# State-space kernel generation: output matmuls deferred into the next loop iteration, with load and output semaphores split

A Trainium2 kernel in raw Bass, reviewed for correctness before it was run.

## The reference

~~~python
import numpy as np
import jax
import jax.numpy as jnp
def _softmax(x, axis=-1):
    return jax.nn.softmax(x, axis=axis)
def _gelu(x):
    return jax.nn.gelu(x, approximate=True)
def _silu(x):
    return jax.nn.silu(x)
def _sigmoid(x):
    return jax.nn.sigmoid(x)
def _layernorm(x, axis=-1, eps=1e-05):
    m = jnp.mean(x, axis=axis, keepdims=True)
    v = jnp.var(x, axis=axis, keepdims=True)
    return (x - m) / jnp.sqrt(v + eps)
def _scatter_add(tgt, idx, src, axis=0):
    return tgt.at[idx].add(src)
def _segment_sum(src, seg, n):
    return jax.ops.segment_sum(src, seg, n)
kernel_name = 'mk_early_fusion_d1_tok_img2048_r4_7557e0'
def setup_inputs(seed: int=0):
    np.random.seed(seed)
    _w = jnp.asarray
    def _rec_inputs():
        import jax
        import jax.numpy as jnp
        _rk = jax.random.key(seed)
        x = -0.0043416 + 0.998921 * jax.random.normal(jax.random.fold_in(_rk, 1), (64, 64, 64, 2), jnp.float32)
        txt = 0.000243251 + 0.0342838 * jax.random.normal(jax.random.fold_in(_rk, 2), (64, 77, 512), jnp.float32)
        return (x, txt)
    x, txt = _rec_inputs()
    def _L0_tok_setup():
        import jax, jax.numpy as jnp
        import numpy as np
        H, N, CH = (64, 64, 1)
        def _r2c(x):
            return x[..., 0] + 1j * x[..., 1]
        def _bilinear(dt, Ac, Bc):
            n = Ac.shape[-1]
            I = jnp.eye(n, dtype=Ac.dtype)
            half = (dt.astype(Ac.real.dtype) / 2)[:, None]
            A_back = I - half * Ac
            A_fwd = I + half * Ac
            dB = dt.astype(Ac.dtype) * jnp.linalg.solve(A_back, Bc[..., None])[..., 0]
            dA = jnp.linalg.solve(A_back, A_fwd)
            return (dA, dB)
        def _krylov(L, dA, dB):
            x = dB[..., None]
            A_ = dA
            while x.shape[-1] < L:
                x = jnp.concatenate([x, jnp.einsum('hnm,hml->hnl', A_, x)], axis=-1)
                A_ = A_ @ A_
            return x[..., :L]
        key = jax.random.key(seed)
        kA, kB, kC, kdt = jax.random.split(key, 4)
        M = jax.random.normal(kA, (H, N, N, 2), dtype=jnp.float32) / np.float32(np.sqrt(N))
        Mc = _r2c(M)
        Ac = 0.5 * (Mc - jnp.conjugate(jnp.swapaxes(Mc, -1, -2))) - 0.5 * jnp.eye(N, dtype=Mc.dtype)
        A = jnp.stack([Ac.real, Ac.imag], axis=-1)
        B = jax.random.normal(kB, (H, N, 2), dtype=jnp.float32)
        C = jax.random.normal(kC, (CH, H, N, 2), dtype=jnp.float32)
        log_dt = jax.random.uniform(kdt, (H, 1), dtype=jnp.float32, minval=np.float32(np.log(0.001)), maxval=np.float32(np.log(0.1)))
        return {'A': A, 'B': B, 'C': C, 'log_dt': log_dt, 'L': 512}
    _L0_tok_all = _L0_tok_setup()
    _L0_tok_in = {k: v for k, v in _L0_tok_all.items() if k in ('A', 'B', 'log_dt')}
    del _L0_tok_all
    def _L0_attn_setup():
        import math
        import jax, jax.numpy as jnp
        import numpy as np
        MODEL_DIM = 512
        N_HEADS = 32
        N_GROUPS = 8
        R = N_HEADS // N_GROUPS
        HEAD_DIM = MODEL_DIM // N_HEADS
        KV_DIM = MODEL_DIM // R
        B, S = (1, 512)
        key = jax.random.key(seed)
        k1, k2, k3 = jax.random.split(key, 3)
        scale = 0.02
        return {'x': jax.random.normal(k1, (B, S, MODEL_DIM), dtype=jnp.float32), 'w_qkv': jax.random.normal(k2, (MODEL_DIM + 2 * KV_DIM, MODEL_DIM), dtype=jnp.float32) * scale, 'b_qkv': jnp.zeros((MODEL_DIM + 2 * KV_DIM,), dtype=jnp.float32), 'w_out': jax.random.normal(k3, (MODEL_DIM, MODEL_DIM), dtype=jnp.float32) * scale, 'b_out': jnp.zeros((MODEL_DIM,), dtype=jnp.float32)}
    _L0_attn_all = _L0_attn_setup()
    _L0_attn_in = {k: v for k, v in _L0_attn_all.items() if k in ('w_qkv', 'b_qkv', 'w_out', 'b_out')}
    del _L0_attn_all
    def _L0_ffn_setup():
        import jax, jax.numpy as jnp
        import numpy as np
        B, S, D_IN, D_OUT = (4, 512, 512, 512)
        EPS = 1e-10
        key = jax.random.key(seed)
        kx, kw, kb = jax.random.split(key, 3)
        x = jax.random.normal(kx, (B, S, D_IN), dtype=jnp.float32)
        weight = jax.random.normal(kw, (D_OUT, D_IN), dtype=jnp.float32) * 0.02
        bias = jax.random.normal(kb, (D_OUT,), dtype=jnp.float32) * 0.02
        return {'x': x, 'weight': weight, 'bias': bias}
    _L0_ffn_all = _L0_ffn_setup()
    _L0_ffn_in = {k: v for k, v in _L0_ffn_all.items() if k in ('weight', 'bias')}
    del _L0_ffn_all
    return {'x': x, 'txt': txt, 'L0_tok_A': _L0_tok_in['A'], 'L0_tok_B': _L0_tok_in['B'], 'L0_tok_log_dt': _L0_tok_in['log_dt'], 'L0_attn_w_qkv': _L0_attn_in['w_qkv'], 'L0_attn_b_qkv': _L0_attn_in['b_qkv'], 'L0_attn_w_out': _L0_attn_in['w_out'], 'L0_attn_b_out': _L0_attn_in['b_out'], 'L0_ffn_weight': _L0_ffn_in['weight'], 'L0_ffn_bias': _L0_ffn_in['bias']}
def reference(x, txt, L0_tok_A, L0_tok_B, L0_tok_log_dt, L0_attn_w_qkv, L0_attn_b_qkv, L0_attn_w_out, L0_attn_b_out, L0_ffn_weight, L0_ffn_bias):
    import jax
    import jax.numpy as jnp
    def _L0_tok_ref(A, B, C, log_dt, L):
        import jax, jax.numpy as jnp
        import numpy as np
        H, N, CH = (64, 64, 1)
        def _r2c(x):
            return x[..., 0] + 1j * x[..., 1]
        def _bilinear(dt, Ac, Bc):
            n = Ac.shape[-1]
            I = jnp.eye(n, dtype=Ac.dtype)
            half = (dt.astype(Ac.real.dtype) / 2)[:, None]
            A_back = I - half * Ac
            A_fwd = I + half * Ac
            dB = dt.astype(Ac.dtype) * jnp.linalg.solve(A_back, Bc[..., None])[..., 0]
            dA = jnp.linalg.solve(A_back, A_fwd)
            return (dA, dB)
        def _krylov(L, dA, dB):
            x = dB[..., None]
            A_ = dA
            while x.shape[-1] < L:
                x = jnp.concatenate([x, jnp.einsum('hnm,hml->hnl', A_, x)], axis=-1)
                A_ = A_ @ A_
            return x[..., :L]
        Ac, Bc, Cc = (_r2c(A), _r2c(B), _r2c(C))
        dt = jnp.exp(log_dt)
        dA, dB = _bilinear(dt, Ac, Bc)
        x = _krylov(L, dA, dB)
        k = jnp.einsum('chn,hnl->chl', Cc, x).real.astype(jnp.float32)
        return k
    def _L0_attn_ref(x, w_qkv, b_qkv, w_out, b_out):
        import math
        import jax, jax.numpy as jnp
        import numpy as np
        MODEL_DIM = 512
        N_HEADS = 32
        N_GROUPS = 8
        R = N_HEADS // N_GROUPS
        HEAD_DIM = MODEL_DIM // N_HEADS
        KV_DIM = MODEL_DIM // R
        B, S = (1, 512)
        Bx, Sx, _ = x.shape
        fused = x @ w_qkv.T + b_qkv
        q = fused[..., :MODEL_DIM]
        k = fused[..., MODEL_DIM:MODEL_DIM + KV_DIM]
        v = fused[..., MODEL_DIM + KV_DIM:]
        q = q.reshape(Bx, Sx, N_GROUPS, R, HEAD_DIM).transpose(0, 2, 3, 1, 4)
        k = k.reshape(Bx, Sx, N_GROUPS, HEAD_DIM).transpose(0, 2, 1, 3)
        v = v.reshape(Bx, Sx, N_GROUPS, HEAD_DIM).transpose(0, 2, 1, 3)
        sim = jnp.einsum('bgrsd,bgtd->bgrst', q, k) / math.sqrt(HEAD_DIM)
        attn = jax.nn.softmax(sim, axis=-1)
        out = jnp.einsum('bgrst,bgtd->bgrsd', attn, v)
        out = out.transpose(0, 3, 1, 2, 4).reshape(Bx, Sx, MODEL_DIM)
        return out @ w_out.T + b_out
    def _L0_ffn_ref(x, weight, bias):
        import jax, jax.numpy as jnp
        import numpy as np
        B, S, D_IN, D_OUT = (4, 512, 512, 512)
        EPS = 1e-10
        scale = jnp.mean(jnp.abs(weight))
        w_t = jnp.clip(jnp.round(weight / (scale + EPS)), -1.0, 1.0)
        w_ste = weight + jax.lax.stop_gradient(w_t * scale - weight)
        return jnp.einsum('bsi,oi->bso', x, w_ste) + bias
    h = _L0_tok_ref(L0_tok_A, L0_tok_B, x, L0_tok_log_dt, 512)
    h = jnp.concatenate([h, txt], axis=1)
    h = h + _L0_attn_ref(_layernorm(h, axis=-1), L0_attn_w_qkv, L0_attn_b_qkv, L0_attn_w_out, L0_attn_b_out)
    h = h + _L0_ffn_ref(_layernorm(h, axis=-1), L0_ffn_weight, L0_ffn_bias)
    return h
_drawn_inputs = setup_inputs
def setup_inputs(seed=0):
    import zlib
    import numpy as np
    out = dict(_drawn_inputs(seed))
    spreads = {'L0_attn_b_qkv': (0.0, 0.1), 'L0_attn_b_out': (0.0, 0.1)}
    factors = {}
    for name, (base, spread) in spreads.items():
        noise = np.random.default_rng([zlib.crc32(name.encode()), seed]).standard_normal(out[name].shape)
        drawn = base * np.exp(spread * noise) if base else spread * noise
        out[name] = jnp.asarray(drawn.astype(out[name].dtype))
    for name, factor in factors.items():
        out[name] = (out[name] * factor).astype(out[name].dtype)
    return out
~~~

## The kernel before

This version passed the check below.

Parts that the change does not touch are left out, as marked.

~~~python
from contextlib import ExitStack
import concourse.bass as bass
import numpy as np
from concourse import mybir
F32 = mybir.dt.float32
F16 = mybir.dt.float16
I32 = mybir.dt.int32
ALU = mybir.AluOpType
ACT = mybir.ActivationFunctionType
AX = mybir.AxisListType
P = 128
B, TK, TT, D = 64, 64, 77, 512
S = TK + TT
NS, L = 64, 512
G, R, HD = 8, 4, 16
KB = D // P
EPS = 1e-5
LN_SCALE = 1024.0
PAIRS = B // 2
TILE = 94
NT = 2 * S // TILE
REM = S - P
MROWS = 96
NEG = -32768.0
DOUBLINGS = 6
SQUARINGS = 8
HC = 4
def sliding(nc, ctx):
    def sb(name, shape, dt):
        return ctx.enter_context(nc.sbuf_tensor(name, shape, dt))
    def pb(name, shape, dt=F32):
        return ctx.enter_context(nc.psum_tensor(name, shape, dt))
    def sem(name):
        return ctx.enter_context(nc.semaphore(name))
    return sb, pb, sem
def constants_and_weights(nc, T, wq_t, bqk_t, bv_row, wo_t, b_out, wf_t, b_ffn):
    with ExitStack() as ctx:
        sb, pb, sem = sliding(nc, ctx)
        wq = sb("wq_raw", [P, KB, 6 * P], F32)
# ... lines 40 to 46 left out
        sc = sb("w_scalars", [P, 16], F32)
        loaded = sem("w_loaded")
        consts = sem("w_consts")
        reduced = sem("w_reduced_ready")
        total = sem("w_total_ready")
        chain = sem("w_scalar_step")
        hi_ready = sem("w_hi_ready")
        with nc.Block() as block:
            @block.sync
            def _(sp):
                sp.dma_start(wq[:], wq_t.rearrange("(m p) c -> p m c", p=P)).then_inc(loaded, 16)
                sp.dma_start(wo[:], wo_t).then_inc(loaded, 16)
                sp.dma_start(wf[:], wf_t.rearrange("(m p) o -> p m o", p=P)).then_inc(loaded, 16)
                sp.dma_start(bqk[:], bqk_t).then_inc(loaded, 16)
                sp.dma_start(bv[:], bv_row.partition_broadcast(P)).then_inc(loaded, 16)
                sp.dma_start(T.bo[:], b_out.partition_broadcast(P)).then_inc(loaded, 16)
                sp.dma_start(T.bf[:], b_ffn.partition_broadcast(P)).then_inc(loaded, 16)
                sp.wait_ge(loaded, 16 * 7)
            @block.gpsimd
            def _(pool):
# ... lines 67 to 93 left out
                step(pool.memset(T.ones128[:], 1.0))
                step(pool.memset(T.sign[0:64], 1.0))
                step(pool.memset(T.sign[64:128], -1.0))
                step(pool.memset(T.unit_block[:], 0.0))
                step(pool.tensor_copy(T.unit_block[0:64, :], T.ident[0:64, 0:64]))
# ... lines 99 to 104 left out
                pool.wait_ge(reduced, 4)
                pool.partition_all_reduce(tot[:, 0:2], red[:, 0:2], P, bass.bass_isa.ReduceOp.max).then_inc(total, 1)
                pool.partition_all_reduce(tot[:, 2:3], red[:, 2:3], P, bass.bass_isa.ReduceOp.add).then_inc(total, 1)
                pool.partition_all_reduce(tot[:, 3:4], red[:, 3:4], P, bass.bass_isa.ReduceOp.max).then_inc(total, 1)
            @block.vector
            def _(dve):
                n = [0]
                def step(ins):
                    n[0] += 1
                    ins.then_inc(chain, 1)
                    dve.wait_ge(chain, n[0])
                dve.wait_ge(loaded, 16 * 7)
                dve.tensor_reduce(red[:, 0:1], wq[:], AX.XY, ALU.max, apply_absolute_value=True).then_inc(reduced, 1)
                dve.tensor_reduce(red[:, 1:2], wo[:], AX.XY, ALU.max, apply_absolute_value=True).then_inc(reduced, 1)
                dve.tensor_reduce(red[:, 2:3], wf[:], AX.XY, ALU.add, apply_absolute_value=True).then_inc(reduced, 1)
                step(dve.tensor_reduce(sc[:, 0:1], bqk[:], AX.X, ALU.max, apply_absolute_value=True))
                step(dve.tensor_reduce(sc[:, 1:2], bv[:], AX.X, ALU.max, apply_absolute_value=True))
                dve.tensor_reduce(red[:, 3:4], sc[:, 0:2], AX.X, ALU.max).then_inc(reduced, 1)
                dve.wait_ge(total, 3)
# ... lines 124 to 158 left out
            def _(act):
                act.wait_ge(chain, 9)
                act.activation(T.wq[:, 0].rearrange("p f m c -> p (f m c)"), wq[:].rearrange("p f c -> p (f c)"), ACT.Copy,
                               scale=T.c_wq[:, 0:1]).then_inc(hi_ready, 1)
                act.activation(T.wo[:, 0], wo[:], ACT.Copy, scale=T.c_wo[:, 0:1]).then_inc(hi_ready, 1)
def state_space_kernel(nc, T, hk, c_t, a_t, b_t, log_dt):
    NC_ = 2
    ITERS = NS // (HC * NC_)
    with ExitStack() as ctx:
        sb, pb, sem = sliding(nc, ctx)
        raw = [sb(f"a_raw{c}", [P, 2, HC, NS], F32) for c in range(NC_)]
        craw = [sb(f"c_raw{c}", [P, HC, NS], F32) for c in range(NC_)]
        mh = [sb(f"m_back{c}", [P, HC, P], F32) for c in range(NC_)]
        mt = [sb(f"m_back_t{c}", [P, HC, P], F32) for c in range(NC_)]
# ... lines 173 to 175 left out
        dt_ = [sb(f"step_t{c}", [P, HC, P], F32) for c in range(NC_)]
        nx = [sb(f"step_krylov{c}", [P, HC, P + L], F32) for c in range(NC_)]
        ct = [sb(f"c_t{c}", [P, HC, NS], F32) for c in range(NC_)]
        small = [sb(f"half_steps{c}", [P, 3, HC], F32) for c in range(NC_)]
        al = [sb(f"alpha{c}", [P, 3, HC], F32) for c in range(NC_)]
        ko = [sb(f"k_out{c}", [P, HC // 2, L], F32) for c in range(NC_)]
        bcol = sb("b_columns", [P, NS], F32)
        half = sb("half_step", [P, NS + HC * NC_], F32)
        hb = sb("half_step_b", [P, NS + HC * NC_], F32)
        pa = [pb(f"s_pa{c}", [P, HC, 128]) for c in range(NC_)]
        pq = [pb(f"s_pq{c}", [P, HC, 256]) for c in range(NC_)]
        pk = [pb(f"s_pk{c}", [P, 512]) for c in range(NC_)]
        loaded0 = sem("s_const_loaded")
        const_dve = sem("s_const_dve")
        const_act = sem("s_const_act")
        loaded = [sem(f"s_loaded{c}") for c in range(NC_)]
        stored = [sem(f"s_stored{c}") for c in range(NC_)]
        by_pe = [sem(f"s_by_pe{c}") for c in range(NC_)]
        by_dve = [sem(f"s_by_dve{c}") for c in range(NC_)]
        by_act = [sem(f"s_by_act{c}") for c in range(NC_)]
        small_ready = [sem(f"s_half_steps_ready{c}") for c in range(NC_)]
        by_pool = [sem(f"s_by_pool{c}") for c in range(NC_)]
        PE_EV = (["transposed", "gram", "colsum"] + [f"r{k}" for k in range(DOUBLINGS)] + ["inverse", "x_first"]
                 + [f"step{k}" for k in range(SQUARINGS + 1)] + [f"out{j}" for j in range(HC // 2)])
        DVE_EV = (["al_max", "alpha", "alpha_neg", "residual", "y_first"] + [f"r{k}" for k in range(1, DOUBLINGS)] + ["y_scaled", "d", "d_t", "x_first"]
                  + [f"step{k}" for k in range(SQUARINGS)] + ["x_last", "out0"])
        ACT_EV = (["m_back_t", "abs_gram"] + [f"r{k}" for k in range(DOUBLINGS - 1)] + ["d_t2"]
                  + [f"step{k}" for k in range(SQUARINGS)] + ["x_last", "c_t", "out1"])
        POOL_EV = ["half_a", "m_back"]
        def value(events, it, event):
            return it * len(events) + (events.index(event) + 1)
        def heads(ap):
            return ap.unsqueeze(1).broadcast_to([P, HC, P])
        with nc.Block() as block:
            @block.sync
            def _(sp):
                sp.dma_start(half[:, 0:NS], log_dt.partition_broadcast(P)).then_inc(loaded0, 16)
                sp.dma_start(bcol[:], b_t).then_inc(loaded0, 16)
                for c in range(NC_):
                    sp.sem_inc(stored[c], 1)
                def load_a(it, c):
                    src = a_t[:, :, bass.ds(it * (HC * NC_) + HC * c, HC), :]
                    sp.dma_start(raw[c][0:64], src).then_inc(loaded[c], 16)
                    for part in range(2):
                        sp.dma_start(raw[c][64:128, part:part + 1], src[:, 1 - part:2 - part]).then_inc(loaded[c], 16)
                def load_c(it, c):
                    sp.dma_start(craw[c][:], c_t[:, bass.ds(it * (HC * NC_) + HC * c, HC), :]).then_inc(loaded[c], 16)
                def store(it, c, j):
                    for e in range(2):
                        sp.dma_start(hk[:, bass.ds(it * (HC * NC_) + HC * c + 2 * j + e, 1), :],
                                     ko[c][64 * e:64 * e + 64, j:j + 1, :]).then_inc(stored[c], 16)
                for c in range(NC_):
                    load_a(0, c)
                    load_c(0, c)
                with sp.Fori(0, ITERS - 1) as it:
                    for c in range(NC_):
                        sp.wait_ge(by_pool[c], value(POOL_EV, it, "m_back"))
                        load_a(it + 1, c)
                    for c in range(NC_):
                        sp.wait_ge(by_act[c], value(ACT_EV, it, "c_t"))
                        load_c(it + 1, c)
                    for c in range(NC_):
                        sp.wait_ge(by_dve[c], value(DVE_EV, it, "out0"))
                        store(it, c, 0)
                    for c in range(NC_):
                        sp.wait_ge(by_act[c], value(ACT_EV, it, "out1"))
                        store(it, c, 1)
                for c in range(NC_):
                    sp.wait_ge(by_dve[c], ITERS * len(DVE_EV))
                    store(ITERS - 1, c, 0)
                    sp.wait_ge(by_act[c], ITERS * len(ACT_EV))
                    store(ITERS - 1, c, 1)
                for c in range(NC_):
                    sp.wait_ge(stored[c], 16 * HC * ITERS + 1)
            @block.gpsimd
            def _(pool):
                with pool.Fori(0, ITERS) as it:
                    for c in range(NC_):
                        pool.wait_ge(loaded[c], it * 64 + 64)
                        pool.wait_ge(small_ready[c], it + 1)
                        pool.tensor_tensor(raw[c][:], raw[c][:], small[c][:, 0:2, :].unsqueeze(3).broadcast_to([P, 2, HC, NS]),
                                           ALU.mult).then_inc(by_pool[c], 1)
                        pool.wait_ge(by_pool[c], value(POOL_EV, it, "half_a"))
                        pool.tensor_tensor(mh[c][:].rearrange("p h (t j) -> p t h j", t=2), raw[c][:],
                                           T.ident[:].rearrange("p (t j) -> p t j", t=2).unsqueeze(2).broadcast_to([P, 2, HC, NS]),
                                           ALU.add).then_inc(by_pool[c], 1)
                        pool.wait_ge(by_pool[c], value(POOL_EV, it, "m_back"))
            @block.tensor
            def _(pe):
                with pe.Fori(0, ITERS) as it:
                    def wd(c, e):
                        pe.wait_ge(by_dve[c], value(DVE_EV, it, e))
                    def wa(c, e):
                        pe.wait_ge(by_act[c], value(ACT_EV, it, e))
                    for c in range(NC_):
                        pe.wait_ge(by_pool[c], value(POOL_EV, it, "m_back"))
                        for h in range(HC):
                            ins = pe.transpose(pa[c][:, h, :], mh[c][:, h, :], T.ident[:])
                        ins.then_inc(by_pe[c], 1)
                        for h in range(HC):
                            ins = pe.matmul(pq[c][:, h // 2, 128 * (h % 2):128 * (h % 2) + 128], mh[c][:, h, :], mh[c][:, h, :], start=True, stop=True)
                        ins.then_inc(by_pe[c], 1)
                    for c in range(NC_):
                        wa(c, "abs_gram")
                        pe.matmul(pq[c][:, 2, :], T.ones128[:], tmp[c][:].rearrange("p h j -> p (h j)"),
                                  start=True, stop=True).then_inc(by_pe[c], 1)
                    for k in range(DOUBLINGS):
                        for c in range(NC_):
                            if k == 0:
                                wd(c, "residual")
                                wa(c, "m_back_t")
                            else:
                                wd(c, "y_first" if k == 1 else f"r{k - 1}")
                                wa(c, f"r{k - 1}")
                            for h in range(HC):
                                if k < DOUBLINGS - 1:
                                    ins = pe.matmul(pa[c][:, h, :], rr[c][:, h, :], rr[c][:, h, :], start=True, stop=True)
                                if k > 0:
                                    ins = pe.matmul(pq[c][:, h // 2, 128 * (h % 2):128 * (h % 2) + 128], rr[c][:, h, :], yy[c][:, h, :],
                                                    start=True, stop=True)
                            ins.then_inc(by_pe[c], 1)
                    for c in range(NC_):
                        wd(c, "y_scaled")
                        for h in range(HC):
                            pe.matmul(pa[c][:, h, :], mt[c][:, h, :], yy[c][:, h, :], start=True, stop=True)
                            ins = pe.matmul(pq[c][:, h // 2, 128 * (h % 2):128 * (h % 2) + 128], yy[c][:, h, :], mt[c][:, h, :], start=True, stop=True)
                        ins.then_inc(by_pe[c], 1)
                    for c in range(NC_):
                        wd(c, "d_t")
                        for h in range(HC):
                            ins = pe.matmul(pq[c][:, h, 0:1], dt_[c][:, h, :], small[c][:, 2, h:h + 1], start=True, stop=True)
                        ins.then_inc(by_pe[c], 1)
                    for k in range(SQUARINGS + 1):
                        n = 1 << k
                        for c in range(NC_):
                            if k == 0:
                                wd(c, "x_first")
                            else:
                                wd(c, f"step{k - 1}")
                                wa(c, f"step{k - 1}")
                            for h in range(HC):
                                if k < SQUARINGS:
                                    pe.matmul(pa[c][:, h, :], nx[c][:, h, 0:P], dt_[c][:, h, :], start=True, stop=True)
                                a = 0 if k < SQUARINGS - 1 else P
                                ins = pe.matmul(pq[c][:, h, 0:P - a + n], dt_[c][:, h, :], nx[c][:, h, a:P + n], start=True, stop=True)
                            ins.then_inc(by_pe[c], 1)
                    for j in range(HC // 2):
                        for c in range(NC_):
                            wa(c, "c_t")
                            if j == 0:
                                wa(c, "x_last")
                                wd(c, "x_last")
                            else:
                                wd(c, "out0")
                            for e in range(2):
                                ins = pe.matmul(pk[c][64 * e:64 * e + 64, :], ct[c][:, 2 * j + e, :], nx[c][:, 2 * j + e, P:P + L],
                                                start=True, stop=True)
                            ins.then_inc(by_pe[c], 1)
            @block.vector
            def _(dve):
                dve.memset(half[:, NS:], 0.0)
                dve.memset(hb[:, NS:], 0.0)
                dve.wait_ge(const_act, 1)
                dve.tensor_scalar(half[:, 0:NS], half[:, 0:NS], 0.5, None, ALU.mult).then_inc(const_dve, 1)
                dve.wait_ge(const_dve, 1)
                dve.tensor_tensor(hb[:, 0:NS], half[:, 0:NS], bcol[:], ALU.mult).then_inc(const_dve, 1)
                dve.wait_ge(const_dve, 2)
                def small_of(it, c):
                    h0 = it * (HC * NC_) + HC * c
                    dve.tensor_scalar(small[c][:, 0, :], half[:, bass.ds(h0, HC)], -1.0, None, ALU.mult)
                    dve.tensor_scalar(small[c][:, 1, :], half[:, bass.ds(h0, HC)], T.sign[:, 0:1], None, ALU.mult)
                    dve.tensor_copy(small[c][:, 2, :], hb[:, bass.ds(h0, HC)]).then_inc(small_ready[c], 1)
                for c in range(NC_):
                    small_of(0, c)
                with dve.Fori(0, ITERS) as it:
                    def wp(c, e):
                        dve.wait_ge(by_pe[c], value(PE_EV, it, e))
                    def wa(c, e):
                        dve.wait_ge(by_act[c], value(ACT_EV, it, e))
                    def wd(c, e):
                        dve.wait_ge(by_dve[c], value(DVE_EV, it, e))
                    def bank(c):
                        return pq[c][:, 0:2, :].rearrange("p a (b j) -> p (a b) j", j=P)
                    for c in range(NC_):
                        wp(c, "colsum")
                        dve.tensor_reduce(al[c][:, 0, :], pq[c][:, 2, :].rearrange("p (h j) -> p h j", h=HC), AX.X, ALU.max).then_inc(by_dve[c], 1)
                        wd(c, "al_max")
                        dve.reciprocal(al[c][:, 1, :], al[c][:, 0, :]).then_inc(by_dve[c], 1)
                        wd(c, "alpha")
                        dve.tensor_scalar(al[c][:, 2, :], al[c][:, 1, :], -1.0, None, ALU.mult).then_inc(by_dve[c], 1)
                        wd(c, "alpha_neg")
                        for h in range(HC):
                            ins = dve.scalar_tensor_tensor(rr[c][:, h, :], bank(c)[:, h, :], al[c][:, 2, h:h + 1], T.ident[:], ALU.mult, ALU.add)
                        ins.then_inc(by_dve[c], 1)
                        wd(c, "residual")
                        dve.tensor_tensor(yy[c][:], rr[c][:], heads(T.ident[:]), ALU.add).then_inc(by_dve[c], 1)
                    for k in range(1, DOUBLINGS):
                        for c in range(NC_):
                            wp(c, f"r{k}")
                            wd(c, "y_first" if k == 1 else f"r{k - 1}")
                            dve.tensor_tensor(yy[c][:], yy[c][:], bank(c), ALU.add).then_inc(by_dve[c], 1)
                            if k == DOUBLINGS - 1:
                                wd(c, f"r{k}")
                                dve.tensor_tensor(yy[c][:], yy[c][:], al[c][:, 1, :].unsqueeze(2).broadcast_to([P, HC, P]),
                                                  ALU.mult).then_inc(by_dve[c], 1)
                    for c in range(NC_):
                        wp(c, "inverse")
                        dve.scalar_tensor_tensor(nx[c][:, :, 0:P], bank(c), 2.0, heads(T.ident[:]), ALU.mult, ALU.subtract).then_inc(by_dve[c], 1)
                        wa(c, "d_t2")
                        dve.tensor_tensor(dt_[c][:], dt_[c][:], heads(T.ident[:]), ALU.subtract).then_inc(by_dve[c], 1)
                    for c in range(NC_):
                        wp(c, "x_first")
                        dve.tensor_tensor(nx[c][:, :, P:P + 1], small[c][:, 2, :].unsqueeze(2), pq[c][:, :, 0:1], ALU.add).then_inc(by_dve[c], 1)
                    for c in range(NC_):
                        wd(c, "x_first")
                        small_of(it + 1, c)
                    for k in range(SQUARINGS):
                        for c in range(NC_):
                            wp(c, f"step{k}")
                            n = 1 << k
                            a = 0
                            if k < SQUARINGS - 1:
                                a = P
                                dve.tensor_copy(nx[c][:, :, 0:P], pq[c][:, :, 0:P])
                            dve.tensor_copy(nx[c][:, :, P + n:P + 2 * n], pq[c][:, :, a:a + n]).then_inc(by_dve[c], 1)
                    for c in range(NC_):
                        wp(c, f"step{SQUARINGS}")
                        dve.tensor_copy(nx[c][:, 0:HC // 2, P + L // 2:P + L], pq[c][:, 0:HC // 2, :]).then_inc(by_dve[c], 1)
                    for c in range(NC_):
                        wp(c, "out0")
                        dve.wait_ge(stored[c], it * (16 * HC) + 1)
                        dve.tensor_copy(ko[c][:, 0, :], pk[c][:]).then_inc(by_dve[c], 1)
            @block.scalar
            def _(act):
                act.wait_ge(loaded0, 32)
                act.activation(half[:, 0:NS], half[:, 0:NS], ACT.Exp).then_inc(const_act, 1)
                with act.Fori(0, ITERS) as it:
                    def wp(c, e):
                        act.wait_ge(by_pe[c], value(PE_EV, it, e))
                    for c in range(NC_):
                        wp(c, "transposed")
                        act.copy(mt[c][:], pa[c][:]).then_inc(by_act[c], 1)
                        wp(c, "gram")
                        gram = pq[c][:, 0:2, :].rearrange("p a (b j) -> p (a b) j", j=P)
                        act.activation(tmp[c][:], gram[:, :, 0:64], ACT.Abs).then_inc(by_act[c], 1)
                    for k in range(DOUBLINGS - 1):
                        for c in range(NC_):
                            wp(c, f"r{k}")
                            if k == 0:
                                act.wait_ge(by_dve[c], value(DVE_EV, it, "y_first"))
                            act.copy(rr[c][:], pa[c][:]).then_inc(by_act[c], 1)
                    for c in range(NC_):
                        wp(c, "inverse")
                        act.mul(dt_[c][:], pa[c][:], 2.0).then_inc(by_act[c], 1)
                    for k in range(SQUARINGS):
                        for c in range(NC_):
                            wp(c, f"step{k}")
                            act.copy(dt_[c][:], pa[c][:]).then_inc(by_act[c], 1)
                    for c in range(NC_):
                        wp(c, f"step{SQUARINGS}")
                        act.copy(nx[c][:, HC // 2:HC, P + L // 2:P + L], pq[c][:, HC // 2:HC, :]).then_inc(by_act[c], 1)
                    for c in range(NC_):
                        act.wait_ge(loaded[c], it * 64 + 64)
                        act.activation(ct[c][:], craw[c][:], ACT.Copy, scale=T.sign[:, 0:1]).then_inc(by_act[c], 1)
                    for c in range(NC_):
                        wp(c, "out1")
                        act.wait_ge(stored[c], it * (16 * HC) + 1)
                        act.copy(ko[c][:, 1, :], pk[c][:]).then_inc(by_act[c], 1)
class Pair:
    def __init__(self, turn, off):
        self.turn, self.off, self.par = turn, off, off % 2
    def at(self, a, c=0):
        return a * self.off + c if self.turn is None else self.turn * (2 * a) + (a * self.off + c)
    def half(self, a, c=0):
        return a * (self.off // 2) + c if self.turn is None else self.turn * a + (a * (self.off // 2) + c)
    def plus(self, k):
        return Pair(self.turn, self.off + k)
    def real(self):
        return self.turn is not None or 0 <= self.off < PAIRS
    def first(self):
        return self.turn is None and self.off == 0
S_MAIN = [(r, g) for r in range(R) for g in range(G)]
S_UNITS = [("main", S_MAIN[i:i + 3]) for i in range(0, len(S_MAIN), 3)] + [("rem", list(range(G))[i:i + 3]) for i in range(0, G, 3)]
E_UNITS = [(h, g) for h in range(2) for g in [G] + list(range(G))]
NSU, NEU = len(S_UNITS), len(E_UNITS)
WEIGHT = {"T1": 5, "T2": 5, "QK": 15, "F": 18, "V": 14, "Oa": 13, "O": 13, "PV0a": 11, "PV0b": 11, "PV0": 10, "PV1a": 11, "PV1b": 11, "PV1": 10}
def schedule():
    def parse(text):
        return [(w.split(".")[0], int(w.split(".")[1]) if "." in w else 0) for w in text.split()]
    even = parse("PV1a T1.0 RELOAD LOAD T1.1 PV1b T1.2 PV1 QK.0 REC1 QK.1 INV1 QKP.0 LN2Y.0 OUT1 QK.2 QKP.1 LN2P.0 QK.3 QKP.2 LN2Y.1 QK.4 QKP.3 LN2P.1 "
                 "PV0a QKP.4 QKMOVE LN2Y.2 T2.0 PV0b LN2P.2 T2.1 MP PV0 BF.0 REC0 T2.2 INV0 "
# ... lines 467 to 481 left out
SPAN_E = (0.04, 0.97)
STEPS = schedule()
PSUM_USERS = ("T1", "T2", "QK", "F", "V", "O", "MT")
PER_PAIR = {"T1": NT, "T2": NT, "QK": R + 1, "F": NT, "V": 2, "O": NT, "MT": 2}
SHIFT = {"T1": 1, "QK": 1, "V": 1, "O": -1, "T2": -2, "F": -2}
USES = [(kind, k if kind != "MT" else (b + 1) % 2, SHIFT[kind] if kind != "MT" else (b + 1) // 2)
# ... lines 488 to 499 left out
def blocks(nc, T, h_text, hk, out):
    scratch = nc.dram_tensor("stack_scratch", (2, P, 2, 2 * R * S + 2 * S), F16).ap()
    QC = 2 * R * S
    with ExitStack() as ctx:
# ... lines 504 to 563 left out
        def normed(w, k, p):
            return hx[:, k, :] if w == 1 else yn2[(k + p.par) % 2][:]
        def gen16(kind, k):
            return gen[bank_of(kind, k)][:].bitcast(F16)
        def slots(eng, emit):
            for i in range(-2, 4):
                emit(Pair(None, i))
            with eng.Fori(2, (PAIRS - 2) // 2) as turn:
                emit(Pair(turn, 0))
                emit(Pair(turn, 1))
# ... lines 574 to 594 left out
        def h_parts(t, p):
            def at(src, b, t0, n):
                return src[bass.ds(p.at(2, b), 1), t0:t0 + n, :]
            parts = []
            edges = sorted({0, TK, S, S + TK, 2 * S} | {TILE * i for i in range(NT + 1)})
            for a, z in zip(edges, edges[1:]):
                b, tok = a // S, a % S
                src = at(hk, b, tok, z - a) if tok < TK else at(h_text, b, tok - TK, z - a)
                parts.append((t[a % TILE:a % TILE + z - a, a // TILE:a // TILE + 1, :], src.rearrange("a t d -> t a d")))
            return parts
        H_PARTS = 6
        with nc.Block() as block:
            @block.sync
            def _(sp):
                def emit(slot):
                    for kind, k, p, b in steps(slot):
                        if kind == "LOAD":
                            if not p.first():
                                sp.wait_ge(lo_ready[1], p.at(NT))
                            for dst, src in h_parts(hx, p):
                                sp.dma_start(dst, src).then_inc(h_loaded, 16)
                        elif kind == "RELOAD":
                            if not p.first():
                                sp.wait_ge(taken["O"], p.at(NT))
                            for dst, src in h_parts(hr, p):
                                sp.dma_start(dst, src).then_inc(h_reloaded, 16)
                        elif kind == "QKMOVE":
                            sp.wait_ge(q_hi, p.at(R + 1, R + 1))
                            sp.wait_ge(q_lo, p.at(R + 1, R + 1))
                            sp.dma_start(scratch[p.par], qn[p.par][:]).then_inc(spilled[p.par], 16)
                            sp.wait_ge(spilled[p.par], p.half(16, 16))
                            src = scratch[p.par].rearrange("(g d) l c -> l d g c", g=G)
                            for j in range(4):
                                rows = slice(HD * j, HD * j + HD)
                                sp.dma_start(T.qs[p.par][rows, :, :], src[j % 2, :, :, 0:QC]).then_inc(stacked[p.par], 16)
                                sp.dma_start(T.ks_max[p.par][rows, :, :], src[j // 2, :, :, QC:]).then_inc(stacked[p.par], 16)
                            for j in range(4):
                                sp.dma_start(T.ks_exp[p.par][HD * j:HD * j + HD, :, :], src[j // 2, :, :, QC:]).then_inc(stacked_exp[p.par], 16)
                        elif kind == "MMOVE":
                            sp.wait_ge(taken["MT"], p.at(2, b + 1))
# ... lines 635 to 637 left out
                        elif kind == "STORE":
                            sp.wait_ge(taken["F"], p.at(NT, k + 1))
                            dst = out.rearrange("(q b) t d -> q (b t) d", b=2)[bass.ds(p.at(1), 1)]
                            sp.dma_start(dst[:, TILE * k:TILE * k + TILE, :].rearrange("q t d -> t q d"), h2[:, k:k + 1, :]).then_inc(out_stored[k], 16)
                slots(sp, emit)
# ... lines 643 to 645 left out
            def _(pe):
                def free_bank(slot_pair, kind, k):
                    shift = SHIFT[kind] if kind != "MT" else 1 - k
                    before = bank_before(slot_pair.plus(-shift), kind, k)
                    if before:
                        pe.wait_ge(taken[before[0]], before[2].at(PER_PAIR[before[0]], before[1] + 1))
                def emit(slot):
                    for kind, k, p, b in steps(slot):
# ... lines 654 to 672 left out
                        elif kind == "V":
# ... lines 674 to 676 left out
                            bank = gen[bank_of(kind, k)]
                            for part in range(2):
                                n = 0
                                for f in range(KB):
                                    for lx, lw in ((0, 0), (1, 0), (0, 1)):
                                        if part == 0:
                                            dst, lhs = bank[:, 0:P], xt[1][:, lx, f, S * k:S * k + P]
                                        else:
                                            dst = bank[0:G * REM, P:2 * P]
                                            lhs = xr[k][:, KB * lx + f, :]
# ... lines 687 to 760 left out
                        elif kind[0:2] == "PV":
# ... lines 762 to 778 left out
                            else:
# ... lines 780 to 782 left out
                                pe.matmul(pso[:, 0:2 * S], vr[p.par][b][0:G * REM, :], probs, start=False, stop=True,
                                          skip_group_check=True).then_inc(pv_done, 1)
                slots(pe, emit)
            @block.scalar
            def _(act):
                def emit(slot):
                    for kind, k, p, b in steps(slot):
                        if kind == "QK":
# ... lines 791 to 794 left out
                            act.activation(yq[k % 2 if p.par == 0 else (k + 1) % 2][:], gen[bank_of(kind, k)][:, 0:2 * S], ACT.Identity,
                                           bias=T.bq[:, k:k + 1], scale=T.f_qkv[:, 0:1]).then_inc(taken["QK"], 1)
                        elif kind == "QKMOVE":
                            act.wait_ge(taken["T1"], p.at(NT, NT))
                            if not p.first():
                                act.wait_ge(done["V"], p.at(2))
                            for bb in range(2):
                                src = xt[1][:, :, :, S * bb + P:S * bb + S].rearrange("p l f t -> p (l f) t").unsqueeze(2)
                                act.copy(xr[bb][:].rearrange("p x (g t) -> p x g t", g=G),
                                         src.broadcast_to([P, 2 * KB, G, REM])).then_inc(x_rem_ready, 1)
                        elif kind == "E":
                            h, g = E_UNITS[k]
# ... lines 807 to 810 left out
                            act.activation(pt[b][0:rows, g, 2 * S * h:2 * S * h + 2 * S], pst[k % 2][0:rows, 0:2 * S], ACT.Exp,
                                           scale=T.f_exp[0:rows, 0:1]).then_inc(e_exp, 1)
                        elif kind in ("LN1P", "LN2P"):
                            w = int(kind[2])
                            act.wait_ge(yn_ready[w], p.at(NT, k + 1))
                            if not p.first():
                                act.wait_ge(done[f"T{w}"], p.at(NT, k - NT + 1))
                            act.copy(xp[w][:, k, 0, :], normed(w, k, p)).then_inc(hi_ready[w], 1)
                        elif kind in ("OUT0", "OUT1"):
                            k = int(kind[3])
# ... lines 821 to 989 left out
def fusion_kernel(nc, c_t, txt, a_t, b_t, log_dt, wq_t, bqk_t, bv_row, wo_t, b_out, wf_t, b_ffn, out):
    hk = nc.dram_tensor("kernel_tokens", (B, TK, D), F32).ap()
    with ExitStack() as ctx:
        sb, _, _ = sliding(nc, ctx)
        T = Tiles()
# ... lines 995 to 1040 left out
def kernel(**inputs):
# ... lines 1042 to 1045 left out
    for name, a in laid_out({k: np.asarray(v) for k, v in inputs.items()}).items():
        arrays[f"in_{name}"] = np.ascontiguousarray(a)
        args.append(nc.dram_tensor(f"in_{name}", a.shape, mybir.dt.from_np(a.dtype), kind="ExternalInput").ap())
    args.append(nc.dram_tensor("out_h", (B, S, D), F32, kind="ExternalOutput").ap())
# ... lines 1050 to 1052 left out
~~~

## The change

The change software-pipelines the state-space loop. The `out` matmuls of one iteration now run in the next one, the first beside the Gram stage and the second after the column sums, so that the tensor engine has work while it would otherwise wait. To allow this, the A and C loads get separate semaphores, and the output handshake moves to `out_by_pe` and `out_by_act`. ScalarE evacuates both output halves, and `ct` is prepared before the squarings. The first iteration is peeled, and an epilogue drains the last output.

~~~diff
--- before.py
+++ after.py
@@ -187,21 +187,24 @@
         pk = [pb(f"s_pk{c}", [P, 512]) for c in range(NC_)]
         loaded0 = sem("s_const_loaded")
         const_dve = sem("s_const_dve")
         const_act = sem("s_const_act")
-        loaded = [sem(f"s_loaded{c}") for c in range(NC_)]
+        a_loaded = [sem(f"s_a_loaded{c}") for c in range(NC_)]
+        c_loaded = [sem(f"s_c_loaded{c}") for c in range(NC_)]
+        out_by_pe = [sem(f"s_out_by_pe{c}") for c in range(NC_)]
+        out_by_act = [sem(f"s_out_by_act{c}") for c in range(NC_)]
         stored = [sem(f"s_stored{c}") for c in range(NC_)]
         by_pe = [sem(f"s_by_pe{c}") for c in range(NC_)]
         by_dve = [sem(f"s_by_dve{c}") for c in range(NC_)]
         by_act = [sem(f"s_by_act{c}") for c in range(NC_)]
         small_ready = [sem(f"s_half_steps_ready{c}") for c in range(NC_)]
         by_pool = [sem(f"s_by_pool{c}") for c in range(NC_)]
         PE_EV = (["transposed", "gram", "colsum"] + [f"r{k}" for k in range(DOUBLINGS)] + ["inverse", "x_first"]
-                 + [f"step{k}" for k in range(SQUARINGS + 1)] + [f"out{j}" for j in range(HC // 2)])
+                 + [f"step{k}" for k in range(SQUARINGS + 1)])
         DVE_EV = (["al_max", "alpha", "alpha_neg", "residual", "y_first"] + [f"r{k}" for k in range(1, DOUBLINGS)] + ["y_scaled", "d", "d_t", "x_first"]
-                  + [f"step{k}" for k in range(SQUARINGS)] + ["x_last", "out0"])
+                  + [f"step{k}" for k in range(SQUARINGS)] + ["x_last"])
         ACT_EV = (["m_back_t", "abs_gram"] + [f"r{k}" for k in range(DOUBLINGS - 1)] + ["d_t2"]
-                  + [f"step{k}" for k in range(SQUARINGS)] + ["x_last", "c_t", "out1"])
+                  + ["c_t"] + [f"step{k}" for k in range(SQUARINGS)] + ["x_last"])
         POOL_EV = ["half_a", "m_back"]
         def value(events, it, event):
             return it * len(events) + (events.index(event) + 1)
         def heads(ap):
@@ -214,13 +217,13 @@
                 for c in range(NC_):
                     sp.sem_inc(stored[c], 1)
                 def load_a(it, c):
                     src = a_t[:, :, bass.ds(it * (HC * NC_) + HC * c, HC), :]
-                    sp.dma_start(raw[c][0:64], src).then_inc(loaded[c], 16)
+                    sp.dma_start(raw[c][0:64], src).then_inc(a_loaded[c], 16)
                     for part in range(2):
-                        sp.dma_start(raw[c][64:128, part:part + 1], src[:, 1 - part:2 - part]).then_inc(loaded[c], 16)
+                        sp.dma_start(raw[c][64:128, part:part + 1], src[:, 1 - part:2 - part]).then_inc(a_loaded[c], 16)
                 def load_c(it, c):
-                    sp.dma_start(craw[c][:], c_t[:, bass.ds(it * (HC * NC_) + HC * c, HC), :]).then_inc(loaded[c], 16)
+                    sp.dma_start(craw[c][:], c_t[:, bass.ds(it * (HC * NC_) + HC * c, HC), :]).then_inc(c_loaded[c], 16)
                 def store(it, c, j):
                     for e in range(2):
                         sp.dma_start(hk[:, bass.ds(it * (HC * NC_) + HC * c + 2 * j + e, 1), :],
                                      ko[c][64 * e:64 * e + 64, j:j + 1, :]).then_inc(stored[c], 16)
@@ -233,26 +236,23 @@
                         load_a(it + 1, c)
                     for c in range(NC_):
                         sp.wait_ge(by_act[c], value(ACT_EV, it, "c_t"))
                         load_c(it + 1, c)
-                    for c in range(NC_):
-                        sp.wait_ge(by_dve[c], value(DVE_EV, it, "out0"))
-                        store(it, c, 0)
-                    for c in range(NC_):
-                        sp.wait_ge(by_act[c], value(ACT_EV, it, "out1"))
-                        store(it, c, 1)
-                for c in range(NC_):
-                    sp.wait_ge(by_dve[c], ITERS * len(DVE_EV))
-                    store(ITERS - 1, c, 0)
-                    sp.wait_ge(by_act[c], ITERS * len(ACT_EV))
-                    store(ITERS - 1, c, 1)
+                    for j in range(HC // 2):
+                        for c in range(NC_):
+                            sp.wait_ge(out_by_act[c], it * (HC // 2) + j + 1)
+                            store(it, c, j)
+                for j in range(HC // 2):
+                    for c in range(NC_):
+                        sp.wait_ge(out_by_act[c], (ITERS - 1) * (HC // 2) + j + 1)
+                        store(ITERS - 1, c, j)
                 for c in range(NC_):
                     sp.wait_ge(stored[c], 16 * HC * ITERS + 1)
             @block.gpsimd
             def _(pool):
                 with pool.Fori(0, ITERS) as it:
                     for c in range(NC_):
-                        pool.wait_ge(loaded[c], it * 64 + 64)
+                        pool.wait_ge(a_loaded[c], it * 48 + 48)
                         pool.wait_ge(small_ready[c], it + 1)
                         pool.tensor_tensor(raw[c][:], raw[c][:], small[c][:, 0:2, :].unsqueeze(3).broadcast_to([P, 2, HC, NS]),
                                            ALU.mult).then_inc(by_pool[c], 1)
                         pool.wait_ge(by_pool[c], value(POOL_EV, it, "half_a"))
@@ -261,9 +261,20 @@
                                            ALU.add).then_inc(by_pool[c], 1)
                         pool.wait_ge(by_pool[c], value(POOL_EV, it, "m_back"))
             @block.tensor
             def _(pe):
-                with pe.Fori(0, ITERS) as it:
+                def out(it, j):
+                    for c in range(NC_):
+                        if j == 0:
+                            pe.wait_ge(by_act[c], value(ACT_EV, it, "x_last"))
+                            pe.wait_ge(by_dve[c], value(DVE_EV, it, "x_last"))
+                        else:
+                            pe.wait_ge(out_by_act[c], it * (HC // 2) + j)
+                        for e in range(2):
+                            ins = pe.matmul(pk[c][64 * e:64 * e + 64, :], ct[c][:, 2 * j + e, :], nx[c][:, 2 * j + e, P:P + L],
+                                            start=True, stop=True)
+                        ins.then_inc(out_by_pe[c], 1)
+                def iteration(it, first):
                     def wd(c, e):
                         pe.wait_ge(by_dve[c], value(DVE_EV, it, e))
                     def wa(c, e):
                         pe.wait_ge(by_act[c], value(ACT_EV, it, e))
@@ -271,15 +282,22 @@
                         pe.wait_ge(by_pool[c], value(POOL_EV, it, "m_back"))
                         for h in range(HC):
                             ins = pe.transpose(pa[c][:, h, :], mh[c][:, h, :], T.ident[:])
                         ins.then_inc(by_pe[c], 1)
+                        if not first:
+                            pe.wait_ge(by_act[c], value(ACT_EV, it - 1, "x_last"))
+                            pe.wait_ge(by_dve[c], value(DVE_EV, it - 1, "x_last"))
                         for h in range(HC):
                             ins = pe.matmul(pq[c][:, h // 2, 128 * (h % 2):128 * (h % 2) + 128], mh[c][:, h, :], mh[c][:, h, :], start=True, stop=True)
                         ins.then_inc(by_pe[c], 1)
+                    if not first:
+                        out(it - 1, 0)
                     for c in range(NC_):
                         wa(c, "abs_gram")
                         pe.matmul(pq[c][:, 2, :], T.ones128[:], tmp[c][:].rearrange("p h j -> p (h j)"),
                                   start=True, stop=True).then_inc(by_pe[c], 1)
+                    if not first:
+                        out(it - 1, 1)
                     for k in range(DOUBLINGS):
                         for c in range(NC_):
                             if k == 0:
                                 wd(c, "residual")
@@ -318,20 +336,13 @@
                                     pe.matmul(pa[c][:, h, :], nx[c][:, h, 0:P], dt_[c][:, h, :], start=True, stop=True)
                                 a = 0 if k < SQUARINGS - 1 else P
                                 ins = pe.matmul(pq[c][:, h, 0:P - a + n], dt_[c][:, h, :], nx[c][:, h, a:P + n], start=True, stop=True)
                             ins.then_inc(by_pe[c], 1)
-                    for j in range(HC // 2):
-                        for c in range(NC_):
-                            wa(c, "c_t")
-                            if j == 0:
-                                wa(c, "x_last")
-                                wd(c, "x_last")
-                            else:
-                                wd(c, "out0")
-                            for e in range(2):
-                                ins = pe.matmul(pk[c][64 * e:64 * e + 64, :], ct[c][:, 2 * j + e, :], nx[c][:, 2 * j + e, P:P + L],
-                                                start=True, stop=True)
-                            ins.then_inc(by_pe[c], 1)
+                iteration(0, True)
+                with pe.Fori(1, ITERS) as it:
+                    iteration(it, False)
+                for j in range(HC // 2):
+                    out(ITERS - 1, j)
             @block.vector
             def _(dve):
                 dve.memset(half[:, NS:], 0.0)
                 dve.memset(hb[:, NS:], 0.0)
@@ -400,25 +411,29 @@
                             dve.tensor_copy(nx[c][:, :, P + n:P + 2 * n], pq[c][:, :, a:a + n]).then_inc(by_dve[c], 1)
                     for c in range(NC_):
                         wp(c, f"step{SQUARINGS}")
                         dve.tensor_copy(nx[c][:, 0:HC // 2, P + L // 2:P + L], pq[c][:, 0:HC // 2, :]).then_inc(by_dve[c], 1)
-                    for c in range(NC_):
-                        wp(c, "out0")
-                        dve.wait_ge(stored[c], it * (16 * HC) + 1)
-                        dve.tensor_copy(ko[c][:, 0, :], pk[c][:]).then_inc(by_dve[c], 1)
             @block.scalar
             def _(act):
                 act.wait_ge(loaded0, 32)
                 act.activation(half[:, 0:NS], half[:, 0:NS], ACT.Exp).then_inc(const_act, 1)
-                with act.Fori(0, ITERS) as it:
+                def out(it):
+                    for j in range(HC // 2):
+                        for c in range(NC_):
+                            act.wait_ge(out_by_pe[c], it * (HC // 2) + j + 1)
+                            act.wait_ge(stored[c], it * (16 * HC) + 1)
+                            act.copy(ko[c][:, j, :], pk[c][:]).then_inc(out_by_act[c], 1)
+                def iteration(it, first):
                     def wp(c, e):
                         act.wait_ge(by_pe[c], value(PE_EV, it, e))
                     for c in range(NC_):
                         wp(c, "transposed")
                         act.copy(mt[c][:], pa[c][:]).then_inc(by_act[c], 1)
                         wp(c, "gram")
                         gram = pq[c][:, 0:2, :].rearrange("p a (b j) -> p (a b) j", j=P)
                         act.activation(tmp[c][:], gram[:, :, 0:64], ACT.Abs).then_inc(by_act[c], 1)
+                    if not first:
+                        out(it - 1)
                     for k in range(DOUBLINGS - 1):
                         for c in range(NC_):
                             wp(c, f"r{k}")
                             if k == 0:
@@ -426,22 +441,22 @@
                             act.copy(rr[c][:], pa[c][:]).then_inc(by_act[c], 1)
                     for c in range(NC_):
                         wp(c, "inverse")
                         act.mul(dt_[c][:], pa[c][:], 2.0).then_inc(by_act[c], 1)
+                    for c in range(NC_):
+                        act.wait_ge(c_loaded[c], it * 16 + 16)
+                        act.activation(ct[c][:], craw[c][:], ACT.Copy, scale=T.sign[:, 0:1]).then_inc(by_act[c], 1)
                     for k in range(SQUARINGS):
                         for c in range(NC_):
                             wp(c, f"step{k}")
                             act.copy(dt_[c][:], pa[c][:]).then_inc(by_act[c], 1)
                     for c in range(NC_):
                         wp(c, f"step{SQUARINGS}")
                         act.copy(nx[c][:, HC // 2:HC, P + L // 2:P + L], pq[c][:, HC // 2:HC, :]).then_inc(by_act[c], 1)
-                    for c in range(NC_):
-                        act.wait_ge(loaded[c], it * 64 + 64)
-                        act.activation(ct[c][:], craw[c][:], ACT.Copy, scale=T.sign[:, 0:1]).then_inc(by_act[c], 1)
-                    for c in range(NC_):
-                        wp(c, "out1")
-                        act.wait_ge(stored[c], it * (16 * HC) + 1)
-                        act.copy(ko[c][:, 1, :], pk[c][:]).then_inc(by_act[c], 1)
+                iteration(0, True)
+                with act.Fori(1, ITERS) as it:
+                    iteration(it, False)
+                out(ITERS - 1)
 class Pair:
     def __init__(self, turn, off):
         self.turn, self.off, self.par = turn, off, off % 2
     def at(self, a, c=0):
~~~

## The check

The check is the build for the chip, then a run in the instruction-level simulator with its race detector on. The run must end, and the outputs must be finite and agree with the reference within bounds. The ways it can end:

A. it passes
B. a data race: two accesses to the same memory (SBUF, PSUM or DRAM) that nothing orders, a PSUM bank conflict among them
C. a semaphore race: a wait that different increments can meet, or an increment or clear that is not ordered with a wait and can change what the wait sees
D. deadlock or hang: instructions wait on each other for ever, whether the build finds the cycle, the simulator stops, or the run times out
E. NaN or inf turns up in an output or on the way
F. wrong values: finite, but they differ from the reference by more than the check allows
G. a read of memory that was never written or still holds another tile's data, or an access out of bounds
H. the build refuses the kernel: no space, an operand or instruction that the hardware rules do not allow, or a check of the builder such as low-precision accumulation
I. the chip stops the program with an error

## The review, before the run

`ITERS` is 8. There are two chains `c`, each with its own buffers and semaphores.

**Event tables.** Each list was compared with program order.
- `ACT_EV` has `c_t` between `d_t2` and `step0`, where the new code issues it.
- `PE_EV` and `DVE_EV` lose only the `out` entries, and their increments move or go with them.
- No `"out0"` or `"out1"` lookup remains.

**`pq` banks.** Bank 0 is `pq[c][:, 0:2]` and bank 1 is `pq[c][:, 2:4]`. The last readers of an iteration are the two `x_last` copies, by DVE on bank 0 and ACT on bank 1. The old `out` stage waited for these before the next Gram. The new code waits for both with `value(..., it - 1, "x_last")` before the Gram matmuls. The column sum into bank 1 comes later in PE order. Safe.

**`pa`.** The transposes of the next iteration now start without an `x_last` wait of their own chain. The last reader of `pa` is ACT's `step7` copy. PE waited for it at `k == 8` through `wa(c, f"step{k - 1}")`, and `k == 8` does not write `pa`. Safe.

**`pk`.** This place deserves the least trust, because `out(it, 0)` has no direct wait for the previous `pk` copy.
- That copy, `out(it-1)` with `j = 1`, runs inside ACT iteration `it`, before ACT's `x_last` of `it`.
- PE's `out(it, 0)` waits for that `x_last`, so in-order completion on ACT covers it. The kernel already relies on the same property on DVE, where only the last of the three `small_of` instructions increments.
- `out(it, 1)` waits `out_by_act >= 2*it + 1`, which is the `j = 0` copy.

**`nx`.** Deferred outputs read columns `P:P+L`. In the next iteration DVE writes `0:P` after `inverse`, which is disjoint, and `P:P+1` after `x_first`. Both PE events follow `out(it-1, 1)`. Safe.

**`ct` and `craw`.** ACT rewrites `ct` after both `wp(c, "inverse")` waits, which are behind both deferred outputs in PE order. PE no longer waits for `c_t` by name, but `x_last` is a higher count on the same `by_act`. `load_c(it+1)` waits for `c_t` of `it`. The `c_loaded` thresholds step by 16, with one DMA per trip.

**`raw` and `mh`.** Three DMAs give 48 per trip, matching `it * 48 + 48`. Pool overwrites `mh` only after `small_ready >= it + 1`, which DVE raises after the previous trip's `x_first`. That is after PE's Gram reads.

**`ko` and `stored`.** Four DMAs per chain per trip give 64, plus the initial 1. ACT waits for `it*64 + 1` before writing, so all stores of the previous trip have landed. By the `j = 1` wait ACT has already met that threshold, so store increments for `j = 0` cannot satisfy it wrongly. The final 513 matches 8 trips.

**Deadlock.**
- PE: `out(it-1,0)` → column sum → `out(it-1,1)`.
- ACT: both `abs_gram` → copies `j = 0` → copies `j = 1`. The column sum needs only `abs_gram`, and the second output needs only the `j = 0` copies.
- SP issues A and C for `it+1` before it blocks on outputs of `it`, which ACT produces in trip `it+1`.
- The last SP loop trip is 6, so trip 7 is loaded before its stores wait. `out_by_act` ends at 16, the last threshold. No cycle found.

**Build and values.** Loop bounds starting at 1 resemble the existing `Fori(2, ...)`. `it - 1` requires subtraction on a loop value, a small risk; its minimum is 0. No new SBUF or PSUM is allocated, and six more semaphores is modest. Arithmetic is unchanged except that ACT, not DVE, copies the fp32 `j = 0` output, as it already did for `j = 1`.

Chances: A 89%, B 4%, C 2%, D 2%, E 0.5%, F 1%, G 0.5%, H 1%, I 0%.

Forecast: A

## The result

The version passed the check.

## Which parts matter

Each of these was run through the same check:

- the change without its part at lines 421 to 443 (from `for k in range(DOUBLINGS - 1):`) of the kernel before: deadlocked ("DeadlockException: Deadlock detected! / simulate(): machine quiescent with 15 timeline(s) still parked — deadlock: /   core 0 I-10866: parked on DeviceAcquire { device: Engine { engine: Pool, component: WAIT_STAGE }, role: OTHER, parts: DeviceParts { mask: 65535, mode: 0 } }")

## Why

The version passed a check that ran with the race detector on. The reasons below are read from the code, except where the one run with a part left out is named.

**`pk`, one bank per chain, written by PE and read by ScalarE.** Within a trip, the second output waits for the copy of the first: `pe.wait_ge(out_by_act[c], it * (HC // 2) + j)`. Across trips there is no direct wait. PE's `out(it, 0)` waits for `value(ACT_EV, it, "x_last")`. ScalarE issues that copy later in its trip `it` than the `j = 1` copy of `out(it - 1)`, so ScalarE's own order closes the gap. If ScalarE called `out(it - 1)` after its `x_last` copies, this cover would be gone, and the loop would also deadlock: PE's `out(it - 1, 1)` would wait for a copy that ScalarE issues only after PE's later squarings (not run).

**`pq`.** The old `out` stage waited for both `x_last` copies before the next Gram matmuls, and that stage has moved. The new lines before the Gram matmuls, with `value(ACT_EV, it - 1, "x_last")` and `value(DVE_EV, it - 1, "x_last")`, replace it. Without them, Gram could overwrite bank 0 of `pq` while DVE still makes its `x_last` copy out of it (not run). Bank 1, which ScalarE copies, is next written by the column sum, behind `abs_gram`.

**`ct`.** PE no longer waits for `c_t` by name. The activation now precedes the squarings, and `ACT_EV` places `c_t` before `step0`, so `x_last` implies it. In the old place, after `x_last`, PE's first output could have read `ct` too early (not run). Overwriting is safe because ScalarE has passed `wp(c, "inverse")` for both chains. PE raises those events after both deferred outputs.

**`nx`.** The deferred outputs read `P:P + L`. DVE's first writes in the next trip go to `0:P`, then to column `P` behind `wp(c, "x_first")`. That PE event follows both outputs.

**Liveness.** In a later trip PE runs Gram, `out(it - 1, 0)`, column sum, `out(it - 1, 1)`. ScalarE runs both `abs_gram` activations and then the four output copies. PE's column sum waits only on `abs_gram`, which ScalarE issues before those copies. Had ScalarE run `out(it - 1)` ahead of `abs_gram`, its `j = 1` copy would wait for a PE matmul that sits behind the column sum, while the column sum waited for `abs_gram` (not run). On SP, both loads for `it + 1` precede the wait for outputs of `it`. Those outputs need the Gram stage of `it + 1`, so the opposite order would close a cycle (not run).

**Counts.** Three A loads give 48 per trip and one C load gives 16. Four stores per chain give 64 on top of the initial 1. `out_by_act` ends at 16 per chain, the last value SP waits for on it.

**The run with a part left out.** The part from line 421 to 443 appears to include `iteration(0, True)`, the new `Fori` and `out(ITERS - 1)`. Without it `iteration` is defined but never called. The body's stale names, such as `"out1"`, are then never evaluated, and in this block ScalarE issues only the `Exp` activation.

PE reaches `wa(c, "abs_gram")` of trip 0, whose increment would come from the uncalled body. DVE waits for `colsum` behind PE. Pool's second trip needs a `small_ready` increment that DVE would issue only after `x_first`. The message fits this with a Pool wait stage, but it names no semaphore.

That run shows that the part as a whole is needed; that the missing calls are the cause is read from the code. It tests none of the single waits above.

## On a chip

The simulator pass does not show that a PE wait on ScalarE's later `x_last` also covers its earlier `pk` read on silicon, where the Trainium skill, "PSUM — Partial Sum Buffer", says a bank collision raises an error and can give wrong data. The same page calls ScalarE's queue strict FIFO, which supports the ordering. No chip run and no timing is shown, so any gain in speed is open as well.

## The review in hindsight

The forecast was right. The deciding step was the work on `pk`, which the review named as the least trusted place. It saw that `out(it, 0)` has no direct wait for the earlier copy and closed the gap through ScalarE's program order.

The second useful step was laying PE's sequence `out(it-1,0)` → column sum → `out(it-1,1)` beside ScalarE's sequence and finding what each wait needs. The `pq`, `ct` and `nx` paragraphs hold against the code.

On `ct`, the review says `x_last` is a higher count on the same `by_act`. The ground for this stands in its event-table entry, which puts `c_t` between `d_t2` and `step0`; the `ct` paragraph does not repeat it. In the old order, with `c_t` after `x_last`, the same argument would fail.

## What to carry to other kernels

When a stage moves into the next loop trip, list every wait it used to perform and find what now protects the buffers those waits covered by side effect. Write out both engines' new orders together and check that neither waits for something the other issues behind a wait that the first can meet only after its own wait. If a loop body becomes a helper function, confirm that each engine rewritten this way calls the body for the peeled trip and the loop, and the deferred part in the epilogue: here, leaving out the part that appears to hold ScalarE's calls ended in a deadlock in simulation.
